# A change to a kernel

A Trainium2 kernel in raw Bass. Each change is traced through the code before it is run; then its result is given, and at the end why.

## The inputs

From the reference program:

~~~python
kernel_name = 'mk_decoder_preln_d2_seqx_r8_1857c7'
~~~

The reference program's inputs, by name, type and shape:

~~~text
x: float32 [16, 128, 128]
ctx_1024: float32 [16, 128, 128]
mask_1x1xSxS2_ik0: int32 [1, 1, 128, 128]
L0_attn_Wq: float32 [4, 128, 128]
L0_attn_bq: float32 [4, 128]
L0_attn_Wk: float32 [4, 128, 128]
L0_attn_bk: float32 [4, 128]
L0_attn_Wv: float32 [4, 128, 128]
L0_attn_bv: float32 [4, 128]
L0_attn_Wo: float32 [4, 128, 128]
L0_attn_bo: float32 [4, 128]
L0_attn_W1: float32 [4, 128, 512]
L0_attn_b1: float32 [4, 512]
L0_attn_W2: float32 [4, 512, 128]
L0_attn_b2: float32 [4, 128]
L0_attn_ln1_s: float32 [4, 128]
L0_attn_ln1_b: float32 [4, 128]
L0_attn_ln2_s: float32 [4, 128]
L0_attn_ln2_b: float32 [4, 128]
L0_attn_lnf_s: float32 [128]
L0_attn_lnf_b: float32 [128]
L0_xattn_Wq: float32 [128, 128]
L0_xattn_bq: float32 [128]
L0_xattn_Wk: float32 [128, 128]
L0_xattn_bk: float32 [128]
L0_xattn_Wv: float32 [128, 128]
L0_xattn_bv: float32 [128]
L0_xattn_Wo: float32 [128, 128]
L0_xattn_bo: float32 [128]
L0_ffn_w1: float32 [512, 128]
L0_ffn_conv_w: float32 [512, 1, 3]
L0_ffn_conv_b: float32 [512]
L0_ffn_w2: float32 [128, 512]
L1_attn_w_qkv_w: float32 [384, 128]
L1_attn_w_qkv_b: float32 [384]
L1_attn_w_out_w: float32 [128, 128]
L1_attn_w_out_b: float32 [128]
L1_xattn_wqg: float32 [128]
L1_xattn_bqg: float32 [128]
L1_xattn_wkg: float32 [128]
L1_xattn_bkg: float32 [128]
L1_xattn_wvg: float32 [128]
L1_xattn_bvg: float32 [128]
L1_xattn_wql: float32 [128]
L1_xattn_bql: float32 [128]
L1_xattn_wkl: float32 [128]
L1_xattn_bkl: float32 [128]
L1_xattn_wvl: float32 [128]
L1_xattn_bvl: float32 [128]
L1_xattn_wp: float32 [128]
L1_xattn_bp: float32 [128]
L1_ffn_Wg: float32 [8, 128, 512]
L1_ffn_Wu: float32 [8, 128, 512]
L1_ffn_Wd: float32 [8, 512, 128]
~~~

## The kernel

This version passes the check below. Parts that the changes do not touch are left out, as marked.

~~~python
from contextlib import ExitStack
import numpy as np
import concourse.bass as bass
from concourse import mybir
F32 = mybir.dt.float32
BF16 = mybir.dt.bfloat16
I32 = mybir.dt.int32
ALU = mybir.AluOpType
ACT = mybir.ActivationFunctionType
AX = mybir.AxisListType
P = 128
NSEQ = 16
SLOTS = 2
G = 4
HALVES = NSEQ // (SLOTS * G)
W = G * P
L = 4
H, DH = 16, 8
FH = 512
CH = FH // P
EH, ED = 4, 32
NEXP = 8
TOPK = 64
ROUNDS = TOPK // 8
EPS = 1e-5
EPS_ATTN = 1e-6
RSQRT_DH = float(1.0 / np.sqrt(np.float32(DH)))
MAGIC = 12582912.0
NEG = -1e9 * float(np.sqrt(DH))
TAKEN = -3.0e38
VA = DH + 2
LN_IN, LN_A, LN_F, LN_B, LN_C, LN_D, LN_E, LN_M = 0, 1, 2 * L + 1, 2 * L + 2, 2 * L + 3, 2 * L + 4, 2 * L + 5, 2 * L + 6
NLN = 2 * L + 7
TR_A, TR_B, TR_D, TR_M = 0, 2 * L, 2 * L + 1, 2 * L + 2
NTR = 2 * L + 3
NB = SLOTS * G
def decoder(nc, x, ctx, mask, aw, acolA, acolB, arow, w2a, bw, bcol, brow, cw, cconv, dw, dcol, drow,
            erow, ecol, mg, mu, md, ident_d, const_d, pos_d, out):
    stack = ExitStack()
    with stack:
        def sb(name, shape, dt=F32):
            return stack.enter_context(nc.sbuf_tensor(name, shape, dt))
        def sem(name):
            return stack.enter_context(nc.semaphore(name))
        def sems(name):
            return [sem(f"{name}{s}") for s in range(SLOTS)]
        def sbs(name, shape, dt=F32):
            return [sb(f"{name}{s}", shape, dt) for s in range(SLOTS)]
        psum = stack.enter_context(nc.psum_tensor("psum", [P, 8, 512], F32))
        def bank(k, n=1):
            return psum[:, k:k + n, :].rearrange("p a c -> p (a c)")
        def bank4(k):
            return psum[:, k, :].rearrange("p (b c) -> p b c", b=G)
        ident = sb("ident", [P, P])
        identb = sb("identb", [P, P], BF16)
        ones = sb("ones", [P, P])
        consts = sb("consts", [P, P + H + 4 + 4])
        same_head = consts[:, 0:P]
        head_of = consts[:, P:P + H]
        head_in_quad = consts[:, P + H:P + H + 4]
        quad_of = consts[:, P + H + 4:P + H + 8]
        pos = sb("pos", [P, P])
        neg_half = sb("neg_half", [P, G])
        zeros = sb("zeros", [P, P])
        maskt = sb("maskt", [P, P], I32)
# ... lines 66 to 100 left out
        big = sbs("big", [P, CH, W])
        qT = sbs("qT", [P, W])
        kT = sbs("kT", [P, W])
# ... lines 104 to 119 left out
        cbuf = sbs("cbuf", [P, G, P + 2])
        yT = kk
        kblk = [sb(f"kblk{i}", [P, 4, P]) for i in range(2)]
        S = [sb(f"S{i}", [P, H, P]) for i in range(2)]
        Wk = [sb(f"Wk{i}", [P, H, P]) for i in range(2)]
        E = [sb(f"E{i}", [P, H, P]) for i in range(2)]
        PT = [sb(f"PT{i}", [P, H, P]) for i in range(2)]
        q2b = [t[:, :, :].rearrange("p h k -> p (h k)")[:, 0:G * FH // 2].bitcast(BF16).rearrange("p (b c) -> p b c", b=G) for t in E]
        q2T = [t[:, :, :].rearrange("p h k -> p (h k)")[:, 0:G * FH // 2].bitcast(BF16).rearrange("p (c t) -> p c t", c=CH) for t in PT]
        m8 = [sb(f"m8{i}", [P, H, 8]) for i in range(2)]
        top8 = sb("top8", [P, H, 8])
        zden = [sb(f"zden{i}", [P, H]) for i in range(2)]
        se = sbs("se", [P, 2 * G, ED])
        sm = sbs("sm", [P, 2 * G])
        seT = sbs("seT", [P, 2 * G, ED])
        ablk = [t[:, 0:2 * G, :] for t in Wk]
        sg = qe
        consts_in, attw_in, cw_in, ew_in = sem("consts_in"), sem("attw_in"), sem("cw_in"), sem("ew_in")
        preset = sem("preset")
# ... lines 139 to 147 left out
        pq_mm, pk_mm, pv_mm, pq_done, pk_done, pv_done = (sem(n) for n in ("pq_mm", "pk_mm", "pv_mm", "pq_done", "pk_done", "pv_done"))
        xba_done = sems("xba_done")
        kblk_done, s_mm, s_out, m_done, sub_done, exp_done, prob_done = (sem(n) for n in ("kblk_done", "s_mm", "s_out", "m_done", "sub_done", "exp_done", "prob_done"))
        pt_mm, pt_done, o_mm, z_done, o_done, t_max, t_rep = (sem(n) for n in ("pt_mm", "pt_done", "o_mm", "z_done", "o_done", "t_max", "t_rep"))
        oT_mm, oT_done, ao_mm = sem("oT_mm"), sem("oT_done"), sem("ao_mm")
        wq_sem = sem("wq_step")
        wsum_mm, wq_done = sem("wsum_mm"), sem("wq_done")
# ... lines 155 to 157 left out
        f_conv, s_preset = sem("f_conv"), sem("s_preset")
# ... lines 159 to 165 left out
        def nth(s, n):
            return n * SLOTS + (s - (SLOTS - 1))
        def met(eng):
            eng.sem_inc({nc.gpsimd: met_pool, nc.vector: met_dve, nc.sync: met_sp}[eng], 1)
        block = stack.enter_context(nc.Block())
        SL = range(SLOTS)
# ... lines 172 to 179 left out
            def load_x(s, first):
                sp.dma_start(xin[s][:, :, :], xv[:, bass.ds(first, G), :]).then_inc(x_in[s], 16)
            def load_ctx(s, first):
                sp.dma_start(ctxt[s][:, :, :], cv[:, bass.ds(first, G), :]).then_inc(ctx_in[s], 16)
            def layer(t, l):
                return t[bass.ds(l, 1)].rearrange("o p c -> (o p) c")
            def row(l, a, b):
                return arow[bass.ds(l, 1), a * P:b * P].to_broadcast([P, (b - a) * P])
            def load_qkv(l):
                sp.dma_start(wqkv[:, :], layer(aw, l)[:, 0:3 * P]).then_inc(wqkv_in, 16)
                sp.dma_start(colA[:, :], layer(acolA, l)).then_inc(wqkv_in, 16)
                sp.dma_start(rowkv[:, :], row(l, 0, 2)).then_inc(wqkv_in, 16)
            def load_out(l):
                sp.dma_start(wo[:, :], layer(aw, l)[:, 3 * P:4 * P]).then_inc(wo_in, 16)
                sp.dma_start(rowo[:, :], row(l, 2, 3)).then_inc(wo_in, 16)
            def load_up(l):
                sp.dma_start(w1[:, :], layer(aw, l)[:, 4 * P:8 * P]).then_inc(w1_in, 16)
                sp.dma_start(colB[:, :], layer(acolB, l)).then_inc(w1_in, 16)
            def load_down(l):
                sp.dma_start(w2[:, :, :].rearrange("p a c -> p (a c)"), layer(w2a, l)).then_inc(w2_in, 16)
                sp.dma_start(row2[:, :], row(l, 3, 4)).then_inc(w2_in, 16)
            def load_expert(k, e):
                sp.dma_start(wg[k][:, :], layer(mg, e)).then_inc(wexp_in[k], 16)
                sp.dma_start(wu[k][:, :], layer(mu, e)).then_inc(wexp_in[k], 16)
                sp.dma_start(wd[k][:, :, :].rearrange("p a c -> p (a c)"), layer(md, e)).then_inc(wexp_in[k], 16)
# ... lines 205 to 244 left out
        def _(pool):
# ... lines 246 to 263 left out
            def ln_rsqrt(s, n):
                pool.wait_ge(ln_var, nth(s, n + 1))
                met(pool)
                pool.tensor_scalar(veps[s][:, :], mv[s][:, :, 1], EPS, None, ALU.add).then_inc(ln_veps, 1)
                pool.wait_ge(ln_veps, nth(s, n + 1))
                pool.tensor_tensor(rstd[s][:, :], veps[s][:, :], neg_half[:, :], ALU.pow).then_inc(ln_rstd, 1)
            def bc(row):
                return row.unsqueeze(1).to_broadcast([P, G, P])
            def core(off, hf, att):
                for b in range(NB + 1):
                    if b < NB:
                        s, c = b // G, b % G
                        if c == 0:
                            pool.wait_ge(pk_done, nth(s, hf * 2 + att + 1))
                        if b >= 2:
                            pool.wait_ge(s_mm, hf * (2 * NB) + (off + b - 1))
                        pool.tensor_tensor(kblk[b % 2][:, :, :],
                                           kT[s][:, c * P:(c + 1) * P].unsqueeze(1).to_broadcast([P, 4, P]),
                                           head_in_quad.unsqueeze(2).to_broadcast([P, 4, P]), ALU.mult).then_inc(kblk_done, 1)
                    if b >= 1:
                        a = b - 1
                        pool.wait_ge(m_done, hf * (2 * NB) + (off + a + 1))
                        if a >= 2:
                            pool.wait_ge(pt_mm, hf * (8 * NB) + 4 * (off + a - 1))
                        pool.tensor_tensor(E[a % 2][:, :, :], S[a % 2][:, :, :],
                                           m8[a % 2][:, :, 0:1].to_broadcast([P, H, P]), ALU.subtract).then_inc(sub_done, 1)
            with pool.Fori(0, HALVES) as hf:
                n0 = hf * NLN
                for s in SL:
# ... lines 293 to 351 left out
        def _(act):
            def hT_copy(s, m, k, scale=None, bias=None):
                act.wait_ge(hT_mm, nth(s, m + 1))
                if scale is None:
                    act.copy(hT[s][:, :], bank(k)).then_inc(hT_done, 1)
                else:
                    act.activation(hT[s][:, :], bank(k), ACT.Identity, bias=bias, scale=scale).then_inc(hT_done, 1)
            def core(off, hf, att):
                for b in range(NB + 2):
                    if att == 1 and b < NB:
                        act.wait_ge(s_mm, hf * (2 * NB) + (off + b + 1))
                        if b >= 2:
                            act.wait_ge(sub_done, hf * (2 * NB) + (off + b - 1))
                            act.wait_ge(t_rep, (hf * NB + (b - 2)) * ROUNDS + 1)
                        act.copy(S[b % 2][:, :, :].rearrange("p h k -> p (h k)"), bank(0, 4)).then_inc(s_out, 1)
                    if 1 <= b <= NB:
                        a = b - 1
                        act.wait_ge(sub_done, hf * (2 * NB) + (off + a + 1))
                        act.activation(E[a % 2][:, :, :], E[a % 2][:, :, :], ACT.Exp, scale=RSQRT_DH).then_inc(exp_done, 1)
                    if b >= 2:
                        a = b - 2
                        for g in range(4):
                            act.wait_ge(pt_mm, hf * (8 * NB) + 4 * (off + a) + g + 1)
                            if g == 0 and a >= 2:
                                act.wait_ge(o_mm, hf * (2 * NB) + (off + a - 1))
                            act.copy(PT[a % 2][:, 4 * g:4 * g + 4, :].rearrange("p h k -> p (h k)"), bank(4 + g % 2)).then_inc(pt_done, 1)
            act.wait_ge(preset, 1)
            with act.Fori(0, HALVES) as hf:
                with act.Fori(0, L) as l:
# ... lines 381 to 401 left out
                for s in SL:
                    act.wait_ge(ctxT_mm, nth(s, hf + 1))
                    act.copy(ctxT[s][:, :], bank(4 * s + 1)).then_inc(ctxT_done, 1)
                for s in SL:
                    hT_copy(s, hf * NTR + TR_B, 4 * s)
                for s in SL:
                    act.wait_ge(pk_mm, nth(s, hf * 2 + 1))
                    act.activation(kT[s][:, :], bank(4 * s + 2), ACT.Identity, bias=catt[0][:, 1:2]).then_inc(pk_done, 1)
                    act.wait_ge(pq_mm, nth(s, hf * 2 + 1))
                    act.activation(qT[s][:, :], bank(4 * s + 1), ACT.Identity, bias=catt[0][:, 0:1]).then_inc(pq_done, 1)
                core(0, hf, 0)
                for s in SL:
                    act.wait_ge(oT_mm, nth(s, hf * 2 + 1))
                    act.copy(atT[s][:, :], bank(s)).then_inc(oT_done, 1)
                act.wait_ge(cw_in, 32)
                act.wait_ge(wq_done, 1)
                for s in SL:
                    act.wait_ge(c_q1T_mm, nth(s, hf + 1))
                    act.copy(hqT[s][:, :], bank(4 * s).bitcast(BF16)[:, 0:W]).then_inc(c_q1T, 1)
                    act.wait_ge(c_rs_mm, nth(s, hf + 1))
                    act.activation(rsb[s][:, :], bank(4 * s + 1), ACT.Copy, scale=wscale[:, 0:1]).then_inc(c_rs, 1)
                for c in range(CH):
                    for s in SL:
# ... lines 425 to 431 left out
                for c in range(CH):
                    for s in SL:
                        act.wait_ge(c_q2T_mm, nth(s, hf * CH + c + 1))
                        act.copy(q2T[s][:, c, :], bank(4 * s + c % 2).bitcast(BF16)[:, 0:W]).then_inc(c_q2T, 1)
                for s in SL:
                    hT_copy(s, hf * NTR + TR_D, 4 * s)
                for s in SL:
                    act.wait_ge(pk_mm, nth(s, hf * 2 + 2))
                    act.activation(kT[s][:, :], bank(4 * s + 2), ACT.Identity, bias=catt[1][:, 1:2]).then_inc(pk_done, 1)
                    act.wait_ge(pq_mm, nth(s, hf * 2 + 2))
                    act.activation(qT[s][:, :], bank(4 * s + 1), ACT.Identity, bias=catt[1][:, 0:1]).then_inc(pq_done, 1)
                core(NB, hf, 1)
                for s in SL:
                    act.wait_ge(oT_mm, nth(s, hf * 2 + 2))
                    act.copy(atT[s][:, :], bank(s)).then_inc(oT_done, 1)
                act.wait_ge(ew_in, 32)
                for s in SL:
                    act.activation(qT[s][:, :], ctxT[s][:, :], ACT.Identity, bias=cole[:, 1:2], scale=cole[:, 0:1]).then_inc(e_v[s], 1)
                    act.activation(kT[s][:, :], ctxT[s][:, :], ACT.Identity, bias=cole[:, 3:4], scale=cole[:, 2:3]).then_inc(e_v[s], 1)
                for s in SL:
                    act.wait_ge(e_sub, nth(s, hf + 1))
                    act.activation(se[s][:, :, :], se[s][:, :, :], ACT.Exp, scale=float(P) ** -0.5).then_inc(e_exp, 1)
                for s in SL:
                    hT_copy(s, hf * NTR + TR_M, 6 + s)
# ... lines 456 to 467 left out
        def _(pe):
            def transposes(dst, src, eye, last_sem):
                for b in range(G):
                    mm = pe.transpose(dst[:, b * P:(b + 1) * P], src[:, b, :], eye)
                mm.then_inc(last_sem, 1)
            def hT_tr(s, n, k):
                pe.wait_ge(ln_h, nth(s, n + 1))
                transposes(bank(k), h[s], ident[:, :], hT_mm)
            def project(att, hf):
                w = watt[att]
                for s in SL:
                    pe.wait_ge(hT_done, nth(s, hf * NTR + ((TR_B, TR_D)[att] + 1)))
                    kvT = ctxT[s] if att == 0 else hT[s]
                    pe.matmul(bank(4 * s + 2), w[:, P:2 * P], kvT[:, :], start=True, stop=True).then_inc(pk_mm, 1)
                    pe.matmul(bank(4 * s + 1), w[:, 0:P], hT[s][:, :], start=True, stop=True).then_inc(pq_mm, 1)
                    for b in range(G):
                        mm = pe.matmul(bank4(4 * s + 3)[:, b, :], kvT[:, b * P:(b + 1) * P], w[:, 2 * P:3 * P], start=True, stop=True)
                    mm.then_inc(pv_mm, 1)
            def core(off, hf, att):
                probs = exp_done if att == 0 else prob_done
                nprobs = hf * NB if att == 1 else hf * (2 * NB)
                pe.wait_ge(pv_done, nth(SLOTS - 1, hf * 2 + att + 1))
                pe.wait_ge(pq_done, nth(SLOTS - 1, hf * 2 + att + 1))
                for b in range(NB + 2):
                    if b < NB:
                        s, c = b // G, b % G
                        n = hf * (2 * NB) + (off + b)
                        pe.wait_ge(kblk_done, n + 1)
                        if b >= 1:
                            pe.wait_ge(s_out, n)
                        for q in range(4):
                            mm = pe.matmul(bank(q), qT[s][32 * q:32 * q + 32, c * P:(c + 1) * P],
                                           kblk[b % 2][32 * q:32 * q + 32, :, :].rearrange("p h k -> p (h k)"), start=True, stop=True)
                        mm.then_inc(s_mm, 1)
                    if b >= 2:
                        a = b - 2
                        s, c = a // G, a % G
                        n = hf * (2 * NB) + (off + a)
                        pe.wait_ge(probs, nprobs + ((off if att == 0 else 0) + a + 1))
                        for g in range(4):
                            if a >= 1 or g >= 2:
                                pe.wait_ge(pt_done, n * 4 + (g - 1))
                            for j in range(4):
                                mm = pe.transpose(bank(4 + g % 2)[:, j * P:(j + 1) * P], E[a % 2][:, 4 * g + j, :], ident[:, :])
                            mm.then_inc(pt_mm, 1)
                        pe.wait_ge(pt_done, n * 4 + 4)
                        if a >= 2:
                            pe.wait_ge(o_done, n - 1)
                        for hd in range(H):
                            mm = pe.matmul(bank(6 + a % 2)[:, hd * VA:(hd + 1) * VA], PT[a % 2][:, hd, :], vaug[s][:, c, hd, :], start=True, stop=True)
                        mm.then_inc(o_mm, 1)
                for s in SL:
                    pe.wait_ge(o_done, hf * (2 * NB) + (off + G * (s + 1)))
                    transposes(bank(s), at[s], ident[:, :], oT_mm)
                for s in SL:
                    pe.wait_ge(oT_done, nth(s, hf * 2 + att + 1))
                    for b in range(G):
                        mm = pe.matmul(bank4(2 + s)[:, b, :], atT[s][:, b * P:(b + 1) * P], watt[att][:, 3 * P:4 * P], start=True, stop=True)
                    mm.then_inc(ao_mm, 1)
# ... lines 527 to 530 left out
            with pe.Fori(0, HALVES) as hf:
# ... lines 532 to 623 left out
                for s in SL:
                    hT_tr(s, n0 + LN_D, 4 * s)
                project(1, hf)
                core(NB, hf, 1)
                for s in SL:
                    pe.wait_ge(e_qk[s], hf * 4 + 4)
                    for k in range(2):
# ... lines 631 to 675 left out
        def _(dve):
# ... lines 677 to 686 left out
            def normalize(s, n, src=None):
                src = xs[s] if src is None else src
                dve.wait_ge(ln_rstd, nth(s, n + 1))
                for b in range(G):
                    ins = dve.tensor_scalar(h[s][:, b, :], src[:, b, :], mv[s][:, b, 0:1], rstd[s][:, b:b + 1], ALU.subtract, ALU.mult)
                ins.then_inc(ln_h, 1)
            def ln(n):
                for s in SL:
                    dve.wait_ge(x_upd, nth(s, n))
                    layer_norm(s, n)
                for s in SL:
                    normalize(s, n)
            def values(att, hf):
                for s in SL:
                    dve.wait_ge(pv_mm, nth(s, hf * 2 + att + 1))
                    for b in range(G):
                        ins = dve.tensor_tensor(vaug[s][:, b, :, 0:DH], bank4(4 * s + 3)[:, b, :].rearrange("p (h d) -> p h d", h=H),
                                                ratt[att][:, 0:P].rearrange("p (h d) -> p h d", h=H), ALU.add)
                    ins.then_inc(pv_done, 1)
            def head_outputs(off, hf, a):
                n = hf * (2 * NB) + (off + a)
                dve.wait_ge(o_mm, n + 1)
                o = bank(6 + a % 2)[:, 0:H * VA].rearrange("p (h d) -> p h d", h=H)
                dve.reciprocal(zden[a % 2][:, :], o[:, :, DH]).then_inc(z_done, 1)
                dve.wait_ge(z_done, n + 1)
                dve.tensor_tensor(at[a // G][:, a % G, :].rearrange("p (h d) -> p h d", h=H), o[:, :, 0:DH],
                                  zden[a % 2][:, :].unsqueeze(2).to_broadcast([P, H, DH]), ALU.mult).then_inc(o_done, 1)
            def residual(att, hf, n):
                for s in SL:
                    dve.wait_ge(ao_mm, nth(s, hf * 2 + att + 1))
                    dve.wait_ge(xba_done[s], hf * 3 + (1, 3)[att])
                    dve.tensor_tensor(xs[s][:, :, :], bank4(2 + s), xb[s][:, :, :], ALU.add).then_inc(x_upd, 1)
            def act_scales(s, n):
                dve.wait_ge(c_step[s], n + 1)
                dve.tensor_scalar(amax[s][:, :], amax[s][:, :], 1e-5, None, ALU.max).then_inc(c_step[s], 1)
                dve.wait_ge(c_step[s], n + 2)
                dve.reciprocal(asc[s][:, :], amax[s][:, :]).then_inc(c_step[s], 1)
                dve.wait_ge(c_step[s], n + 3)
                dve.tensor_scalar(asc[s][:, :], asc[s][:, :], 127.0, None, ALU.mult).then_inc(c_step[s], 1)
# ... lines 726 to 745 left out
            with dve.Fori(0, HALVES) as hf:
# ... lines 747 to 797 left out
                for s in SL:
                    dve.wait_ge(ln_h, nth(s, n0 + (LN_F + 1)))
                    dve.tensor_tensor(h[s][:, :, :], h[s][:, :, :], rowf[:, 0:P].unsqueeze(1).to_broadcast([P, G, P]), ALU.mult).then_inc(f_scaled[s], 1)
                    dve.wait_ge(f_scaled[s], hf * 2 + 1)
                    dve.tensor_tensor(h[s][:, :, :], h[s][:, :, :], rowf[:, P:2 * P].unsqueeze(1).to_broadcast([P, G, P]), ALU.add).then_inc(f_scaled[s], 1)
                    dve.wait_ge(f_scaled[s], hf * 2 + 2)
                    dve.tensor_tensor(xs[s][:, :, :], xin[s][:, :, :], h[s][:, :, :], ALU.add).then_inc(x_upd, 1)
                    dve.wait_ge(x_upd, nth(s, n0 + (LN_F + 1)))
                    dve.sem_inc(xin_used[s], 1)
                for t in range(2):
                    dve.memset(S[t][:, :, :], NEG).then_inc(s_preset, 1)
                ln(n0 + LN_B)
                values(0, hf)
                for b in range(NB + 2):
                    if b < NB:
                        n = hf * (2 * NB) + b
                        dve.wait_ge(s_mm, n + 1)
                        if b == 0:
                            dve.wait_ge(s_preset, hf * 2 + 2)
                        if b >= 2:
                            dve.wait_ge(sub_done, n - 1)
                        met(dve)
                        dve.copy_predicated(S[b % 2][:, :, :], maskt[:, :].unsqueeze(1).to_broadcast([P, H, P]),
                                            bank(0, 4).rearrange("p (h k) -> p h k", h=H)).then_inc(s_out, 1)
                        dve.wait_ge(s_out, n + 1)
                        dve.tensor_reduce(m8[b % 2][:, :, 0:1].rearrange("p h o -> p (h o)"), S[b % 2][:, :, :], AX.X, ALU.max).then_inc(m_done, 1)
                    if b >= 2:
                        head_outputs(0, hf, b - 2)
                residual(0, hf, n0 + LN_B)
                ln(n0 + LN_C)
                cs = hf * 13
                for s in SL:
                    dve.wait_ge(ln_h, nth(s, n0 + (LN_C + 1)))
                    dve.tensor_reduce(amax[s][:, :], h[s][:, :, :], AX.X, ALU.max, apply_absolute_value=True).then_inc(c_step[s], 1)
                    act_scales(s, cs)
                    dve.tensor_scalar(deq[s][:, :], amax[s][:, :], 1.0 / 127.0, None, ALU.mult).then_inc(c_step[s], 1)
                    dve.wait_ge(c_step[s], cs + 5)
                    dve.tensor_tensor(yT[s][:, :, :], ident[:, :].unsqueeze(1).to_broadcast([P, G, P]),
# ... lines 836 to 856 left out
                for s in SL:
# ... lines 858 to 867 left out
                    dve.wait_ge(c_step[s], cs + 13)
                    dve.tensor_scalar(q2b[s][:, :, :], q2b[s][:, :, :], -128.0, None, ALU.max).then_inc(c_q2, 1)
                for s in SL:
                    dve.wait_ge(c_f2_mm, nth(s, hf + 1))
                    for b in range(G):
                        ins = dve.scalar_tensor_tensor(xs[s][:, b, :], bank4(4 * s + 2)[:, b, :], deq[s][:, b:b + 1], xs[s][:, b, :], ALU.mult, ALU.add)
                    ins.then_inc(x_upd, 1)
                ln(n0 + LN_D)
                values(1, hf)
                for b in range(NB + 2):
                    if b < NB:
                        n = hf * (2 * NB) + (NB + b)
                        t = b % 2
                        r0 = (hf * NB + b) * ROUNDS
                        dve.wait_ge(s_out, n + 1)
                        if b >= 2:
                            dve.wait_ge(sub_done, n - 1)
                        met(dve)
                        for hd in range(H):
                            ins = dve.max(m8[t][:, hd, :], S[t][:, hd, :])
                        ins.then_inc(m_done, 1)
                        dve.wait_ge(m_done, n + 1)
                        met(dve)
                        for hd in range(H):
                            ins = dve.match_replace(Wk[t][:, hd, :], m8[t][:, hd, :], S[t][:, hd, :], TAKEN)
                        ins.then_inc(t_rep, 1)
                        with dve.Fori(1, ROUNDS) as r:
                            dve.wait_ge(t_rep, r0 + r)
                            met(dve)
                            for hd in range(H):
                                ins = dve.max(top8[:, hd, :], Wk[t][:, hd, :])
                            ins.then_inc(t_max, 1)
                            dve.wait_ge(t_max, (hf * NB + b) * (ROUNDS - 1) + r)
                            met(dve)
                            for hd in range(H):
                                ins = dve.match_replace(Wk[t][:, hd, :], top8[:, hd, :], Wk[t][:, hd, :], TAKEN)
                            ins.then_inc(t_rep, 1)
                        dve.wait_ge(t_rep, r0 + ROUNDS)
                        dve.wait_ge(exp_done, n + 1)
                        dve.scalar_tensor_tensor(E[t][:, :, :], Wk[t][:, :, :], TAKEN, E[t][:, :, :], ALU.is_equal, ALU.mult).then_inc(prob_done, 1)
                    if b >= 2:
                        head_outputs(NB, hf, b - 2)
                residual(1, hf, n0 + LN_D)
                ln(n0 + LN_E)
                for s in SL:
                    e = hf * 5
                    sc = bank(4 + s)[:, 0:2 * G * ED].rearrange("p (a e) -> p a e", a=2 * G)
                    dve.wait_ge(e_s_mm, nth(s, hf + 1))
                    dve.tensor_reduce(sm[s][:, :], sc, AX.X, ALU.max).then_inc(e_step[s], 1)
                    dve.wait_ge(e_step[s], e + 1)
                    dve.tensor_tensor(se[s][:, :, :], sc, sm[s][:, :].unsqueeze(2).to_broadcast([P, 2 * G, ED]), ALU.subtract).then_inc(e_sub, 1)
                for s in SL:
                    e = hf * 5
# ... lines 921 to 950 left out
def kernel(x, ctx_1024, mask_1x1xSxS2_ik0, **w):
    import concourse.bacc as _bacc
    from concourse.bass_utils import run_bass_kernel_spmd as _run
    def a(name):
        return np.asarray(w[name])
    def rows(*vs):
        return np.concatenate([np.asarray(v).reshape(1, -1) for v in vs], axis=1)
    def cols(*vs):
        return np.stack([np.asarray(v).reshape(-1) for v in vs], axis=1)
    def chunked(m):
        m = m.reshape(m.shape[:-2] + (CH, P, m.shape[-1]))
        return np.moveaxis(m, -3, -2).reshape(m.shape[:-3] + (P, CH * m.shape[-1]))
# ... lines 963 to 968 left out
    qkvb = a("L1_attn_w_qkv_b").reshape(H, 3, DH).transpose(1, 0, 2).reshape(3, P)
    r = np.arange(P)
    const = np.concatenate([r[:, None] // DH == r[None, :] // DH, r[:, None] // DH == np.arange(H)[None, :],
                            r[:, None] % 32 // DH == np.arange(4)[None, :], r[:, None] // 32 == np.arange(4)[None, :]], axis=1).astype(np.float32)
    half = P // 2
    freq = np.exp(np.arange(half, dtype=np.float32) * np.float32(-np.log(10000.0) / (half - 1))).astype(np.float32)
    ang = ((np.arange(P, dtype=np.float32) + np.float32(1.0))[:, None] * freq[None, :]).astype(np.float32)
    pos = np.concatenate([np.sin(ang), np.cos(ang)], axis=1).astype(np.float32)
    ins = {
        "x": x, "ctx": ctx_1024, "mask": np.asarray(mask_1x1xSxS2_ik0).reshape(P, P),
        "aw": np.concatenate([wq4, wk4, wv4, wo4, a("L0_attn_W1")], axis=2),
        "acolA": np.stack([a("L0_attn_ln1_s"), a("L0_attn_ln1_b"), a("L0_attn_bq")], axis=2),
        "acolB": np.concatenate([a("L0_attn_ln2_s")[:, :, None], a("L0_attn_ln2_b")[:, :, None], b1], axis=2),
        "arow": arrow, "w2a": chunked(a("L0_attn_W2")),
# ... lines 983 to 995 left out
    for name, v in ins.items():
        v = np.ascontiguousarray(v)
        arrays[f"in_{name}"] = v
        args.append(nc.dram_tensor(f"in_{name}", v.shape, mybir.dt.from_np(v.dtype), kind="ExternalInput").ap())
    out = nc.dram_tensor("out_x", (NSEQ, P, P), F32, kind="ExternalOutput").ap()
# ... lines 1001 to 1004 left out
~~~

## The check

Each version is built for the chip and then run in the instruction-level simulator with its race detector on. The run must end, and the outputs must be finite and agree with the reference within bounds. A version can fail by a data race, a semaphore race, a deadlock, NaN or inf, wrong values, a read of memory that it has not written, or a refusal by the build. The simulator fills memory that was never written with NaN and refuses most reads of bytes that still belong to an earlier tile.

## Change 1, to the kernel above

~~~diff
--- before.py
+++ after.py
@@ -28,6 +28,9 @@
 MAGIC = 12582912.0
 NEG = -1e9 * float(np.sqrt(DH))
 TAKEN = -3.0e38
+FAR = float(2 ** 100)
+NEAR = 16
+TSTEPS = 9
 VA = DH + 2
 LN_IN, LN_A, LN_F, LN_B, LN_C, LN_D, LN_E, LN_M = 0, 1, 2 * L + 1, 2 * L + 2, 2 * L + 3, 2 * L + 4, 2 * L + 5, 2 * L + 6
 NLN = 2 * L + 7
@@ -54,11 +57,12 @@
         ident = sb("ident", [P, P])
         identb = sb("identb", [P, P], BF16)
         ones = sb("ones", [P, P])
-        consts = sb("consts", [P, P + H + 4 + 4])
+        consts = sb("consts", [P, P + H + 4 + 4 + NEAR])
         same_head = consts[:, 0:P]
         head_of = consts[:, P:P + H]
         head_in_quad = consts[:, P + H:P + H + 4]
         quad_of = consts[:, P + H + 4:P + H + 8]
+        half_count = consts[:, P + H + 8:P + H + 8 + NEAR]
         pos = sb("pos", [P, P])
         neg_half = sb("neg_half", [P, G])
         zeros = sb("zeros", [P, P])
@@ -120,19 +124,32 @@
         cbuf = sbs("cbuf", [P, G, P + 2])
         yT = kk
         kblk = [sb(f"kblk{i}", [P, 4, P]) for i in range(2)]
-        S = [sb(f"S{i}", [P, H, P]) for i in range(2)]
-        Wk = [sb(f"Wk{i}", [P, H, P]) for i in range(2)]
+        S = [sb(f"S{i}", [P, H, P]) for i in range(3)]
+        Wk = sb("Wk", [P, H, P])
+        far = [sb(f"far{i}", [P, H, P], BF16) for i in range(2)]
+        cnt, dist, above, ngr, fmul, fadd, okd, okh, theta = ([sb(f"{n}{i}", [P, H]) for i in range(2)] for n in (
+            "cnt", "dist", "above", "ngr", "fmul", "fadd", "okd", "okh", "theta"))
+        near = sb("near", [P, H, NEAR])
+        hit = [sb(f"hit{i}", [P, H, NEAR]) for i in range(2)]
+        same = sb("same", [P, H, NEAR])
+        picked = sb("picked", [P, H])
+        okq = [sb(f"okq{i}", [P, 4]) for i in range(2)]
+        bad = [sb(f"bad{i}", [1, 5], I32) for i in range(2)]
+        settled_f = [sb(f"settled_f{i}", [1, 1]) for i in range(2)]
+        ksum = sbs("ksum", [P, G])
+        kmean = sbs("kmean", [P, G, H])
+        tmean = sbs("tmean", [P, G, H])
         E = [sb(f"E{i}", [P, H, P]) for i in range(2)]
-        PT = [sb(f"PT{i}", [P, H, P]) for i in range(2)]
+        PT = [t[:, :, :].rearrange("p c t -> p (c t)").rearrange("p (h k) -> p h k", h=H) for t in big]
         q2b = [t[:, :, :].rearrange("p h k -> p (h k)")[:, 0:G * FH // 2].bitcast(BF16).rearrange("p (b c) -> p b c", b=G) for t in E]
         q2T = [t[:, :, :].rearrange("p h k -> p (h k)")[:, 0:G * FH // 2].bitcast(BF16).rearrange("p (c t) -> p c t", c=CH) for t in PT]
-        m8 = [sb(f"m8{i}", [P, H, 8]) for i in range(2)]
+        smax = [sb(f"smax{i}", [P, H]) for i in range(2)]
         top8 = sb("top8", [P, H, 8])
         zden = [sb(f"zden{i}", [P, H]) for i in range(2)]
         se = sbs("se", [P, 2 * G, ED])
         sm = sbs("sm", [P, 2 * G])
         seT = sbs("seT", [P, 2 * G, ED])
-        ablk = [t[:, 0:2 * G, :] for t in Wk]
+        ablk = [Wk[:, 2 * G * s:2 * G * (s + 1), :] for s in range(SLOTS)]
         sg = qe
         consts_in, attw_in, cw_in, ew_in = sem("consts_in"), sem("attw_in"), sem("cw_in"), sem("ew_in")
         preset = sem("preset")
@@ -148,7 +165,9 @@
         pq_mm, pk_mm, pv_mm, pq_done, pk_done, pv_done = (sem(n) for n in ("pq_mm", "pk_mm", "pv_mm", "pq_done", "pk_done", "pv_done"))
         xba_done = sems("xba_done")
         kblk_done, s_mm, s_out, m_done, sub_done, exp_done, prob_done = (sem(n) for n in ("kblk_done", "s_mm", "s_out", "m_done", "sub_done", "exp_done", "prob_done"))
-        pt_mm, pt_done, o_mm, z_done, o_done, t_max, t_rep = (sem(n) for n in ("pt_mm", "pt_done", "o_mm", "z_done", "o_done", "t_max", "t_rep"))
+        pt_mm, pt_done, o_mm, z_done, o_done = (sem(n) for n in ("pt_mm", "pt_done", "o_mm", "z_done", "o_done"))
+        ksum_done, kmean_done, tmean_mm, tmean_done = (sem(n) for n in ("ksum_done", "kmean_done", "tmean_mm", "tmean_done"))
+        t_side, far_done, t_step, ok_done, bad_mm, bad_done = (sem(n) for n in ("t_side", "far_done", "t_step", "ok_done", "bad_mm", "bad_done"))
         oT_mm, oT_done, ao_mm = sem("oT_mm"), sem("oT_done"), sem("ao_mm")
         wq_sem = sem("wq_step")
         wsum_mm, wq_done = sem("wsum_mm"), sem("wq_done")
@@ -285,8 +304,8 @@
                         pool.wait_ge(m_done, hf * (2 * NB) + (off + a + 1))
                         if a >= 2:
                             pool.wait_ge(pt_mm, hf * (8 * NB) + 4 * (off + a - 1))
-                        pool.tensor_tensor(E[a % 2][:, :, :], S[a % 2][:, :, :],
-                                           m8[a % 2][:, :, 0:1].to_broadcast([P, H, P]), ALU.subtract).then_inc(sub_done, 1)
+                        pool.tensor_tensor(E[a % 2][:, :, :], S[a % 3][:, :, :],
+                                           smax[a % 2][:, :].unsqueeze(2).to_broadcast([P, H, P]), ALU.subtract).then_inc(sub_done, 1)
             with pool.Fori(0, HALVES) as hf:
                 n0 = hf * NLN
                 for s in SL:
@@ -356,25 +375,38 @@
                     act.copy(hT[s][:, :], bank(k)).then_inc(hT_done, 1)
                 else:
                     act.activation(hT[s][:, :], bank(k), ACT.Identity, bias=bias, scale=scale).then_inc(hT_done, 1)
-            def core(off, hf, att):
+            def copy_probs(off, hf, a):
+                for g in range(4):
+                    act.wait_ge(pt_mm, hf * (8 * NB) + 4 * (off + a) + g + 1)
+                    if g == 0 and a >= 2:
+                        act.wait_ge(o_mm, hf * (2 * NB) + (off + a - 1))
+                    act.copy(PT[a % 2][:, 4 * g:4 * g + 4, :].rearrange("p h k -> p (h k)"), bank(4 + g % 2)).then_inc(pt_done, 1)
+            def exponentials(off, hf, a):
+                act.wait_ge(sub_done, hf * (2 * NB) + (off + a + 1))
+                act.activation(E[a % 2][:, :, :], E[a % 2][:, :, :], ACT.Exp, scale=RSQRT_DH).then_inc(exp_done, 1)
+            def core_cross(hf):
                 for b in range(NB + 2):
-                    if att == 1 and b < NB:
-                        act.wait_ge(s_mm, hf * (2 * NB) + (off + b + 1))
-                        if b >= 2:
-                            act.wait_ge(sub_done, hf * (2 * NB) + (off + b - 1))
-                            act.wait_ge(t_rep, (hf * NB + (b - 2)) * ROUNDS + 1)
-                        act.copy(S[b % 2][:, :, :].rearrange("p h k -> p (h k)"), bank(0, 4)).then_inc(s_out, 1)
                     if 1 <= b <= NB:
-                        a = b - 1
-                        act.wait_ge(sub_done, hf * (2 * NB) + (off + a + 1))
-                        act.activation(E[a % 2][:, :, :], E[a % 2][:, :, :], ACT.Exp, scale=RSQRT_DH).then_inc(exp_done, 1)
+                        exponentials(0, hf, b - 1)
                     if b >= 2:
-                        a = b - 2
-                        for g in range(4):
-                            act.wait_ge(pt_mm, hf * (8 * NB) + 4 * (off + a) + g + 1)
-                            if g == 0 and a >= 2:
-                                act.wait_ge(o_mm, hf * (2 * NB) + (off + a - 1))
-                            act.copy(PT[a % 2][:, 4 * g:4 * g + 4, :].rearrange("p h k -> p (h k)"), bank(4 + g % 2)).then_inc(pt_done, 1)
+                        copy_probs(0, hf, b - 2)
+            def core_topk(hf):
+                for b in range(NB + 2):
+                    if b < NB:
+                        act.wait_ge(s_mm, hf * (2 * NB) + (NB + b + 1))
+                        if b >= 3:
+                            act.wait_ge(prob_done, hf * NB + (b - 2))
+                        act.copy(S[b % 3][:, :, :].rearrange("p h k -> p (h k)"), bank(0, 4)).then_inc(s_out, 1)
+                    if 1 <= b <= NB:
+                        exponentials(NB, hf, b - 1)
+                    if b < NB:
+                        act.wait_ge(t_side, hf * (4 * NB) + 4 * (b + 1))
+                        for hd in range(H):
+                            ins = act.activation(far[b % 2][:, hd, :], far[b % 2][:, hd, :], ACT.Identity,
+                                                 bias=fadd[b % 2][:, hd:hd + 1], scale=fmul[b % 2][:, hd:hd + 1])
+                        ins.then_inc(far_done, 1)
+                    if b >= 2:
+                        copy_probs(NB, hf, b - 2)
             act.wait_ge(preset, 1)
             with act.Fori(0, HALVES) as hf:
                 with act.Fori(0, L) as l:
@@ -409,7 +441,7 @@
                     act.activation(kT[s][:, :], bank(4 * s + 2), ACT.Identity, bias=catt[0][:, 1:2]).then_inc(pk_done, 1)
                     act.wait_ge(pq_mm, nth(s, hf * 2 + 1))
                     act.activation(qT[s][:, :], bank(4 * s + 1), ACT.Identity, bias=catt[0][:, 0:1]).then_inc(pq_done, 1)
-                core(0, hf, 0)
+                core_cross(hf)
                 for s in SL:
                     act.wait_ge(oT_mm, nth(s, hf * 2 + 1))
                     act.copy(atT[s][:, :], bank(s)).then_inc(oT_done, 1)
@@ -440,7 +472,10 @@
                     act.activation(kT[s][:, :], bank(4 * s + 2), ACT.Identity, bias=catt[1][:, 1:2]).then_inc(pk_done, 1)
                     act.wait_ge(pq_mm, nth(s, hf * 2 + 2))
                     act.activation(qT[s][:, :], bank(4 * s + 1), ACT.Identity, bias=catt[1][:, 0:1]).then_inc(pq_done, 1)
-                core(NB, hf, 1)
+                for s in SL:
+                    act.wait_ge(tmean_mm, nth(s, hf + 1))
+                    act.mul(tmean[s][:, :, :].rearrange("p b h -> p (b h)"), bank(4 * s + 1)[:, 0:G * H], 1.0 / P).then_inc(tmean_done, 1)
+                core_topk(hf)
                 for s in SL:
                     act.wait_ge(oT_mm, nth(s, hf * 2 + 2))
                     act.copy(atT[s][:, :], bank(s)).then_inc(oT_done, 1)
@@ -483,11 +518,20 @@
                     for b in range(G):
                         mm = pe.matmul(bank4(4 * s + 3)[:, b, :], kvT[:, b * P:(b + 1) * P], w[:, 2 * P:3 * P], start=True, stop=True)
                     mm.then_inc(pv_mm, 1)
+            def mean_scores(hf):
+                for s in SL:
+                    pe.wait_ge(pq_done, nth(s, hf * 2 + 2))
+                    pe.wait_ge(kmean_done, nth(s, hf + 1))
+                    for b in range(G):
+                        mm = pe.matmul(bank(4 * s + 1)[:, b * H:(b + 1) * H], qT[s][:, b * P:(b + 1) * P], kmean[s][:, b, :], start=True, stop=True)
+                    mm.then_inc(tmean_mm, 1)
             def core(off, hf, att):
                 probs = exp_done if att == 0 else prob_done
                 nprobs = hf * NB if att == 1 else hf * (2 * NB)
                 pe.wait_ge(pv_done, nth(SLOTS - 1, hf * 2 + att + 1))
                 pe.wait_ge(pq_done, nth(SLOTS - 1, hf * 2 + att + 1))
+                if att == 1:
+                    pe.wait_ge(tmean_done, nth(SLOTS - 1, hf + 1))
                 for b in range(NB + 2):
                     if b < NB:
                         s, c = b // G, b % G
@@ -499,6 +543,9 @@
                             mm = pe.matmul(bank(q), qT[s][32 * q:32 * q + 32, c * P:(c + 1) * P],
                                            kblk[b % 2][32 * q:32 * q + 32, :, :].rearrange("p h k -> p (h k)"), start=True, stop=True)
                         mm.then_inc(s_mm, 1)
+                    if att == 1 and 1 <= b <= NB:
+                        pe.wait_ge(ok_done, hf * NB + b)
+                        pe.matmul(bank(6 + (b - 1) % 2)[:, 200:204], ones[:, :], okq[(b - 1) % 2][:, :], start=True, stop=True).then_inc(bad_mm, 1)
                     if b >= 2:
                         a = b - 2
                         s, c = a // G, a % G
@@ -624,6 +671,7 @@
                 for s in SL:
                     hT_tr(s, n0 + LN_D, 4 * s)
                 project(1, hf)
+                mean_scores(hf)
                 core(NB, hf, 1)
                 for s in SL:
                     pe.wait_ge(e_qk[s], hf * 4 + 4)
@@ -711,6 +759,103 @@
                 dve.wait_ge(z_done, n + 1)
                 dve.tensor_tensor(at[a // G][:, a % G, :].rearrange("p (h d) -> p h d", h=H), o[:, :, 0:DH],
                                   zden[a % 2][:, :].unsqueeze(2).to_broadcast([P, H, DH]), ALU.mult).then_inc(o_done, 1)
+            def above_mean(hf, b):
+                t, s, c = b % 2, b // G, b % G
+                k = hf * (4 * NB) + 4 * b
+                if c == 0:
+                    dve.wait_ge(tmean_done, nth(s, hf + 1))
+                dve.wait_ge(s_out, hf * (2 * NB) + (NB + b + 1))
+                for hd in range(H):
+                    ins = dve.tensor_scalar(far[t][:, hd, :], S[b % 3][:, hd, :], tmean[s][:, c, hd:hd + 1], 0.0, ALU.is_ge, ALU.add,
+                                            accum_out=cnt[t][:, hd:hd + 1])
+                ins.then_inc(t_side, 1)
+                dve.wait_ge(t_side, k + 1)
+                dve.tensor_scalar(above[t][:, :], cnt[t][:, :], float(TOPK), None, ALU.is_ge)
+                dve.tensor_scalar(okd[t][:, :], cnt[t][:, :], -1.0, TOPK - 0.5, ALU.mult, ALU.add)
+                dve.tensor_scalar(dist[t][:, :], cnt[t][:, :], TOPK - 0.5, None, ALU.subtract).then_inc(t_side, 1)
+                dve.wait_ge(t_side, k + 2)
+                dve.tensor_tensor(dist[t][:, :], dist[t][:, :], okd[t][:, :], ALU.max)
+                dve.tensor_scalar(ngr[t][:, :], above[t][:, :], -2.0, 1.0, ALU.mult, ALU.add)
+                dve.tensor_scalar(fmul[t][:, :], above[t][:, :], -2.0 * FAR, FAR, ALU.mult, ALU.add)
+                dve.tensor_scalar(fadd[t][:, :], above[t][:, :], FAR, None, ALU.mult).then_inc(t_side, 1)
+                dve.wait_ge(t_side, k + 3)
+                dve.tensor_scalar(okd[t][:, :], dist[t][:, :], NEAR - 1.0, None, ALU.is_le)
+                dve.tensor_tensor(hit[t][:, :, :], half_count.unsqueeze(1).to_broadcast([P, H, NEAR]),
+                                  dist[t][:, :].unsqueeze(2).to_broadcast([P, H, NEAR]), ALU.is_equal).then_inc(t_side, 1)
+            def short_way(hf, b):
+                t = b % 2
+                k = (hf * NB + b) * TSTEPS
+                dve.wait_ge(far_done, hf * NB + (b + 1))
+                for hd in range(H):
+                    ins = dve.scalar_tensor_tensor(Wk[:, hd, :], S[b % 3][:, hd, :], ngr[t][:, hd:hd + 1], far[t][:, hd, :], ALU.mult, ALU.subtract)
+                ins.then_inc(t_step, 1)
+                dve.wait_ge(t_step, k + 1)
+                met(dve)
+                for hd in range(H):
+                    ins = dve.max(near[:, hd, 0:8], Wk[:, hd, :])
+                ins.then_inc(t_step, 1)
+                dve.wait_ge(t_step, k + 2)
+                met(dve)
+                for hd in range(H):
+                    ins = dve.match_replace(Wk[:, hd, :], near[:, hd, 0:8], Wk[:, hd, :], TAKEN)
+                ins.then_inc(t_step, 1)
+                dve.wait_ge(t_step, k + 3)
+                met(dve)
+                for hd in range(H):
+                    ins = dve.max(near[:, hd, 8:16], Wk[:, hd, :])
+                ins.then_inc(t_step, 1)
+                dve.wait_ge(t_step, k + 4)
+                dve.tensor_tensor(same[:, :, :], hit[t][:, :, :], near[:, :, :], ALU.mult).then_inc(t_step, 1)
+                dve.wait_ge(t_step, k + 5)
+                dve.tensor_reduce(picked[:, :], same[:, :, :], AX.X, ALU.add).then_inc(t_step, 1)
+                dve.wait_ge(t_step, k + 6)
+                dve.tensor_tensor(theta[t][:, :], picked[:, :], ngr[t][:, :], ALU.mult)
+                dve.tensor_tensor(same[:, :, :], near[:, :, :], picked[:, :].unsqueeze(2).to_broadcast([P, H, NEAR]), ALU.is_equal).then_inc(t_step, 1)
+                dve.wait_ge(t_step, k + 7)
+                dve.tensor_reduce(okh[t][:, :], same[:, :, :], AX.X, ALU.add).then_inc(t_step, 1)
+                dve.wait_ge(t_step, k + 8)
+                dve.scalar_tensor_tensor(okh[t][:, :], okh[t][:, :], 1.0, okd[t][:, :], ALU.is_equal, ALU.mult).then_inc(t_step, 1)
+                dve.wait_ge(t_step, k + 9)
+                dve.tensor_reduce(okq[t][:, :], okh[t][:, :].rearrange("p (q j) -> p q j", j=4), AX.X, ALU.add).then_inc(ok_done, 1)
+            def long_way(b, q):
+                heads = range(4 * q, 4 * q + 4)
+                dve.drain()
+                for r in range(ROUNDS):
+                    src = S[b % 3] if r == 0 else Wk
+                    for hd in heads:
+                        dve.max(near[:, hd, 0:8], src[:, hd, :])
+                    dve.drain()
+                    for hd in heads:
+                        dve.match_replace(Wk[:, hd, :], near[:, hd, 0:8], src[:, hd, :], TAKEN)
+                    dve.drain()
+                for hd in heads:
+                    dve.scalar_tensor_tensor(E[b % 2][:, hd, :], Wk[:, hd, :], TAKEN, E[b % 2][:, hd, :], ALU.is_equal, ALU.mult)
+            def keep_from_theta(b, heads):
+                for hd in heads:
+                    dve.scalar_tensor_tensor(E[b % 2][:, hd, :], S[b % 3][:, hd, :], theta[b % 2][:, hd:hd + 1], E[b % 2][:, hd, :], ALU.is_ge, ALU.mult)
+            def weights(hf, b):
+                t = b % 2
+                n = hf * NB + b
+                dve.wait_ge(bad_mm, n + 1)
+                dve.tensor_scalar(bad[t][0:1, 0:4], bank(6 + t)[0:1, 200:204], -1.0, float(4 * P), ALU.mult, ALU.add)
+                dve.tensor_reduce(settled_f[t][0:1, 0:1], bank(6 + t)[0:1, 200:204], AX.X, ALU.add).then_inc(bad_done, 1)
+                dve.wait_ge(bad_done, n * 2 + 1)
+                dve.tensor_scalar(bad[t][0:1, 4:5], settled_f[t][0:1, 0:1], 1.0, None, ALU.mult).then_inc(bad_done, 1)
+                dve.wait_ge(exp_done, hf * (2 * NB) + (NB + b + 1))
+                dve.wait_ge(bad_done, n * 2 + 2)
+                met(dve)
+                settled = dve.value_load(bad[t][0:1, 4:5], min_val=0, max_val=H * P)
+                with dve.If(settled < H * P):
+                    for q in range(4):
+                        unsettled = dve.value_load(bad[t][0:1, q:q + 1], min_val=0, max_val=4 * P)
+                        with dve.If(unsettled > 0):
+                            long_way(b, q)
+                        with dve.Else():
+                            keep_from_theta(b, range(4 * q, 4 * q + 4))
+                with dve.Else():
+                    keep_from_theta(b, range(H))
+                dve.drain()
+                dve.sem_inc(prob_done, 1)
             def residual(att, hf, n):
                 for s in SL:
                     dve.wait_ge(ao_mm, nth(s, hf * 2 + att + 1))
@@ -804,7 +949,7 @@
                     dve.tensor_tensor(xs[s][:, :, :], xin[s][:, :, :], h[s][:, :, :], ALU.add).then_inc(x_upd, 1)
                     dve.wait_ge(x_upd, nth(s, n0 + (LN_F + 1)))
                     dve.sem_inc(xin_used[s], 1)
-                for t in range(2):
+                for t in range(3):
                     dve.memset(S[t][:, :, :], NEG).then_inc(s_preset, 1)
                 ln(n0 + LN_B)
                 values(0, hf)
@@ -813,14 +958,14 @@
                         n = hf * (2 * NB) + b
                         dve.wait_ge(s_mm, n + 1)
                         if b == 0:
-                            dve.wait_ge(s_preset, hf * 2 + 2)
+                            dve.wait_ge(s_preset, hf * 3 + 3)
                         if b >= 2:
                             dve.wait_ge(sub_done, n - 1)
                         met(dve)
-                        dve.copy_predicated(S[b % 2][:, :, :], maskt[:, :].unsqueeze(1).to_broadcast([P, H, P]),
+                        dve.copy_predicated(S[b % 3][:, :, :], maskt[:, :].unsqueeze(1).to_broadcast([P, H, P]),
                                             bank(0, 4).rearrange("p (h k) -> p h k", h=H)).then_inc(s_out, 1)
                         dve.wait_ge(s_out, n + 1)
-                        dve.tensor_reduce(m8[b % 2][:, :, 0:1].rearrange("p h o -> p (h o)"), S[b % 2][:, :, :], AX.X, ALU.max).then_inc(m_done, 1)
+                        dve.tensor_reduce(smax[b % 2][:, :], S[b % 3][:, :, :], AX.X, ALU.max).then_inc(m_done, 1)
                     if b >= 2:
                         head_outputs(0, hf, b - 2)
                 residual(0, hf, n0 + LN_B)
@@ -874,39 +1019,26 @@
                     ins.then_inc(x_upd, 1)
                 ln(n0 + LN_D)
                 values(1, hf)
-                for b in range(NB + 2):
+                for s in SL:
+                    dve.wait_ge(pk_done, nth(s, hf * 2 + 2))
+                    dve.tensor_reduce(ksum[s][:, :], kT[s][:, :].rearrange("p (b t) -> p b t", b=G), AX.X, ALU.add).then_inc(ksum_done, 1)
+                    dve.wait_ge(ksum_done, nth(s, hf + 1))
+                    dve.tensor_tensor(kmean[s][:, :, :], ksum[s][:, :].unsqueeze(2).to_broadcast([P, G, H]),
+                                      head_of.unsqueeze(1).to_broadcast([P, G, H]), ALU.mult).then_inc(kmean_done, 1)
+                for b in range(NB + 3):
                     if b < NB:
-                        n = hf * (2 * NB) + (NB + b)
-                        t = b % 2
-                        r0 = (hf * NB + b) * ROUNDS
-                        dve.wait_ge(s_out, n + 1)
+                        above_mean(hf, b)
+                    if b >= 3:
+                        head_outputs(NB, hf, b - 3)
+                    if 1 <= b <= NB:
+                        short_way(hf, b - 1)
+                    if b < NB:
+                        dve.wait_ge(s_out, hf * (2 * NB) + (NB + b + 1))
                         if b >= 2:
-                            dve.wait_ge(sub_done, n - 1)
-                        met(dve)
-                        for hd in range(H):
-                            ins = dve.max(m8[t][:, hd, :], S[t][:, hd, :])
-                        ins.then_inc(m_done, 1)
-                        dve.wait_ge(m_done, n + 1)
-                        met(dve)
-                        for hd in range(H):
-                            ins = dve.match_replace(Wk[t][:, hd, :], m8[t][:, hd, :], S[t][:, hd, :], TAKEN)
-                        ins.then_inc(t_rep, 1)
-                        with dve.Fori(1, ROUNDS) as r:
-                            dve.wait_ge(t_rep, r0 + r)
-                            met(dve)
-                            for hd in range(H):
-                                ins = dve.max(top8[:, hd, :], Wk[t][:, hd, :])
-                            ins.then_inc(t_max, 1)
-                            dve.wait_ge(t_max, (hf * NB + b) * (ROUNDS - 1) + r)
-                            met(dve)
-                            for hd in range(H):
-                                ins = dve.match_replace(Wk[t][:, hd, :], top8[:, hd, :], Wk[t][:, hd, :], TAKEN)
-                            ins.then_inc(t_rep, 1)
-                        dve.wait_ge(t_rep, r0 + ROUNDS)
-                        dve.wait_ge(exp_done, n + 1)
-                        dve.scalar_tensor_tensor(E[t][:, :, :], Wk[t][:, :, :], TAKEN, E[t][:, :, :], ALU.is_equal, ALU.mult).then_inc(prob_done, 1)
-                    if b >= 2:
-                        head_outputs(NB, hf, b - 2)
+                            dve.wait_ge(sub_done, hf * (2 * NB) + (NB + b - 1))
+                        dve.tensor_reduce(smax[b % 2][:, :], S[b % 3][:, :, :], AX.X, ALU.max).then_inc(m_done, 1)
+                    if 1 <= b <= NB:
+                        weights(hf, b - 1)
                 residual(1, hf, n0 + LN_D)
                 ln(n0 + LN_E)
                 for s in SL:
@@ -969,7 +1101,8 @@
     qkvb = a("L1_attn_w_qkv_b").reshape(H, 3, DH).transpose(1, 0, 2).reshape(3, P)
     r = np.arange(P)
     const = np.concatenate([r[:, None] // DH == r[None, :] // DH, r[:, None] // DH == np.arange(H)[None, :],
-                            r[:, None] % 32 // DH == np.arange(4)[None, :], r[:, None] // 32 == np.arange(4)[None, :]], axis=1).astype(np.float32)
+                            r[:, None] % 32 // DH == np.arange(4)[None, :], r[:, None] // 32 == np.arange(4)[None, :],
+                            np.zeros((P, 1)) + np.arange(NEAR)[None, :] + 0.5], axis=1).astype(np.float32)
     half = P // 2
     freq = np.exp(np.arange(half, dtype=np.float32) * np.float32(-np.log(10000.0) / (half - 1))).astype(np.float32)
     ang = ((np.arange(P, dtype=np.float32) + np.float32(1.0))[:, None] * freq[None, :]).astype(np.float32)
~~~

### Trace

1. Hunks in order.
- Constants FAR, NEAR=16, TSTEPS=9.
- `consts` widened by 16 columns, view `half_count`.
- `S` gets three copies, `Wk` one; new `far` (bf16), `[P, H]` statistics, `near`, `hit`, `same`, `okq`, `bad`, `ksum`, `kmean`, `tmean`; `PT` becomes a view of `big`; `m8` becomes `smax`; `ablk` takes two halves of `Wk`.
- Semaphores `t_max`, `t_rep` go; ten arrive.
- Pool reads `S[a % 3]`, `smax`.
- ACT: `core_cross`, `core_topk`, the `tmean` copy.
- PE: `mean_scores` into banks 1 and 5, a count matmul into bank 6/7 columns 200:204.
- DVE: `above_mean`, `short_way`, `weights`, three memsets, a loop of NB+3 trips.
- Host: 16 constant columns 0.5..15.5.

2. Space. `S` +8 KiB, `Wk` -8, `far` +8, `PT` -16; the small tiles add under 7 KiB and `m8` gives 1 KiB back. Use shrinks. Constant width is P+H+8+16 on both sides; the load itself is left out.

3. Selection arithmetic. For count c of scores at or above the mean, c≥64 gives `ngr`=-1, `fmul`=-FAR, `fadd`=FAR. Side 1 becomes 0 and side 0 becomes FAR, so `Wk` is -S on the upper side and -S-FAR elsewhere. The wanted entry is index c-64 among the smallest of the upper side; `dist`=c-63.5 matches `half_count` at that index. For c<64, `ngr`=1, upper entries get FAR subtracted, and `dist`=63.5-c selects index 63-c among the lower ones. Both sides hold enough elements. 2^100 is exact in bf16, and near-side values have 0 subtracted, so `theta` is bitwise a score. Could a tie break the count? `okd` demands dist≤15, so at most index 14; the next neighbour is visible and a repeat makes the `same` sum 2, sending that head to `long_way`. An unselected head gives `picked`=0 and `okd`=0, with no NaN from 0 times -FAR.

4. Mean scores. `kmean` is the key sum masked per head, and the ACT copy scales by 1/P. `tmean_mm` for hf=0 reaches 1, 2 against `nth(s, 1)` = 1, 2; hf=1 needs 3, 4. Is bank 1 still being read? `pe.wait_ge(pq_done, nth(s, hf * 2 + 2))` follows ACT's read. Score matmuls then overwrite banks 0..3, and transposes bank 5; `pe.wait_ge(tmean_done, nth(SLOTS - 1, hf + 1))` closes both. The matmul shape is 128 tokens by 16 heads, with disjoint columns and no accumulation, so `first_mm` clearing of written bits costs nothing.

5. S rotation. Cross: b=0 waits `s_preset` 3 in half 0 and 6 in half 1, matching three memsets each. At b=3, slot 0 is reused after `sub_done` covers block 1, hence block 0. Top-k: ACT at b=3 waits `prob_done` 1 before overwriting `S[0]`; block 0's Pool subtraction precedes its exp, which `weights` waited for. At b=7 the wait is 5, covering block 4, the last holder of slot 1. `smax[b % 2]` is guarded by `sub_done` through b-2.

6. `above_mean` increments `t_side` four times, with ACT waiting 4(b+1). Each dependent group waits for the preceding group's final increment. `okd` first serves as scratch, is read by the max, then is rewritten after k+3. `far[t]` goes DVE, ACT in place, then DVE after `far_done`. `fmul[t]` is reused at b+2 only after that wait. Bias and scale are `[P, 1]` fp32 operands, legal for ACT.

7. `short_way` makes nine `t_step` increments: subtract, max, replace, max, product, sum, theta/same, count, product. k+9 is then waited on before `okq`. The Trainium skill warns that a same-engine read after write needs ordering; every dependent pair has a wait. The independent pair at k+6 shares only inputs.

8. Count matmul. PE at b=3 writes block 2's counts to bank 6, which holds block 0's output. Can DVE still be reading it? `head_outputs(NB, hf, 0)` runs in DVE trip 3 ahead of `short_way(hf, 2)`, and PE waits for that trip's `ok_done`. Block 2's output later enters bank 6 after `prob_done` 3, past the DVE read of counts. At b=8 PE writes block 7's counts to bank 7 after `head_outputs` of block 5. The skill's bank × quadrant rule is thereby met; columns 200:204 lie outside 0:160 too.

9. `weights`. `bad_done` gives 2n+1, then 2n+2. Partition 0 holds sums up to 512 per quad and 2048 in all. Integer destinations are SBUF, and loads come after the second wait. Settled everywhere gives 2048 and the Else branch. In `long_way`, dependent instructions are separated by `dve.drain()`, including one before reusing `near` and `Wk`; r=0 reads `S`, later rounds `Wk`. Eight rounds of eight take 64. The `prob_done` increment is a separate sequencer operation. The skill says a trailing nop increment is unsafe, while drain waits for idleness; here `dve.drain()` directly precedes `dve.sem_inc(prob_done, 1)`, so it is not the bare nop case. Whether the detector models this identically is not printed.

10. Progress. ACT trip b copies S(b), does exp(b-1), far(b), PT(b-2). DVE trip b needs S(b), then output b-3, far(b-1), later exp(b-1) and bad(b-1). PE trip b needs S(b-1) copied, `ok_done` b-1 and probabilities b-2 from DVE trip b-1. Trip 0 gives S(0), counts and `m_done`; trip 1 gives exp(0) and probabilities(0); a middle trip b=4 takes output 1 from PE trip 3, whose PT copies belong to ACT trip 3. Trip 10 of DVE takes output 7 from PE trip 9. Pool's pt wait for b-3 belongs to PE trip b-1. No cycle appears.

11. `PT` over `big`: 4·512 equals 16·128 elements. The ACT copy into PT waits for `pt_mm`, which PE issues after its earlier FFN matmuls. PE reads finish in program order, so old `big` reads on PE precede it. `q2T[s]` overwrites `big[s]` only after that slot's `c_q2T_mm`, which depends on all of `q2b[s]`. The conv lines that use `big` are partly left out, so nothing further is claimed there. `ablk` has eight disjoint head rows per slot; its writers are left out, and `Wk`'s final DVE use precedes the final drain.

12. Removed waits on `t_rep` and `t_max` go with their producers; ACT's former `t_rep` guard on S is replaced by `prob_done`. No printed line retains `m8`.

13. Weighing. No certain fault emerged. The riskiest access is the PE write of counts into a bank also used for attention output; `pe.wait_ge(ok_done, hf * NB + b)`, after the DVE output read, closes it. Remaining risk lies in the branch and drain handling and the hidden `big` users. The forecast is a pass.

Verdict before the run: it passes the check (chance of passing: 77 in 100).

### Result

The version passed the check.

## Why change 1 passed

A near version failed with a data race:

~~~text
RaceCondition: Single-core race (core 0)
READ(dist0) without proper synchronization with prior op WRITE(dist0) which is DVE instruction #580, but this READ is only synchronized with DVE instructions through #579.
Prior Instruction I-4102 : DVE TensorTensor wait:S[t_side]>=R[DVE_tmp_4099] out=[dt.float32@dist0_set:[[16, 128], [1, 16]]] in=[dt.float32@dist0_set:[[16, 128], [1, 16]], dt.float32@okd0_set:[[16, 128], [1, 16]]] op=AluOpType.max 
[cut]
~~~

From that version to this one:

~~~diff
--- before.py
+++ after.py
@@ -779,4 +779,5 @@
                 dve.tensor_scalar(fmul[t][:, :], above[t][:, :], -2.0 * FAR, FAR, ALU.mult, ALU.add)
                 dve.tensor_scalar(fadd[t][:, :], above[t][:, :], FAR, None, ALU.mult).then_inc(t_side, 1)
+                dve.wait_ge(t_side, k + 3)
                 dve.tensor_scalar(okd[t][:, :], dist[t][:, :], NEAR - 1.0, None, ALU.is_le)
                 dve.tensor_tensor(hit[t][:, :, :], half_count.unsqueeze(1).to_broadcast([P, H, NEAR]),
~~~

The near version breaks in `above_mean`, where `dist` and `okd` are rewritten and reread within a few DVE instructions. The first `dist[t]` is published by `t_side` at k + 2. Then `dve.tensor_tensor(dist[t][:, :], dist[t][:, :], okd[t][:, :], ALU.max)` overwrites it, with no increment of its own. The group's increment to k + 3 sits on the later `fadd` write, and `dve.wait_ge(t_side, k + 3)` orders that whole group before `okd` and `hit` read `dist`.

The near version lacks that line. Its message names the `ALU.max` as prior write, DVE instruction #580, while the reader is synchronized only through #579, likely the `dist` subtraction that carries the increment to k + 2. The reading instruction is cut off; likely it is the `ALU.is_le` into `okd`, the first reader.

The rule comes from the message: program order on DVE does not order a read after a write; a wait or an explicit drain must cover the writer. The skill page on the Vector engine agrees that a same-engine read-after-write needs a semaphore. It also measured that one intervening DVE op removed the stale read. Here `ngr`, `fmul` and `fadd` intervene, so harm on a chip is unclear and not run.

The trace in hindsight. Step 6 decided it: "Each dependent group waits for the preceding group's final increment", with `okd` "rewritten after k+3", is the line the near version lacks. It did not spell out the `dist` reads that the message names. 

The result settles, for the checker, step 9's doubt about `dve.drain()` followed by `dve.sem_inc(prob_done, 1)`, and step 13's about hidden `big` users, on the paths the run took. It does not show whether `long_way` was entered.

Step 11 rested on left-out lines: `c_q2T_mm` "depends on all of q2b[s]" has no printed producer, and the writers of `ablk` are not printed. Step 2 left the constant load open for the same reason.

To carry over. When a chain of small Vector-engine statistics is added, check for each rewritten tile that a wait covers the increment on its latest write or on a later Vector compute instruction, not an earlier one, or that an explicit drain follows that write, before the next Vector instruction that reads it.
